# A change to a kernel

A Trainium2 kernel in raw Bass. Each change is traced through the code before it is run; then its result is given, and at the end why.

## The inputs

The reference program's inputs, by name, type and shape:

~~~text
x: float32 [16, 128, 512]
ctx_1024: float32 [16, 2048, 512]
L0_xattn_wq: float32 [512, 512]
L0_xattn_bq: float32 [512]
L0_xattn_wk: float32 [512, 512]
L0_xattn_bk: float32 [512]
L0_xattn_wv: float32 [512, 512]
L0_xattn_bv: float32 [512]
L0_xattn_wo: float32 [512, 512]
L0_xattn_bo: float32 [512]
L0_attn_in_proj_w: float32 [2048, 512]
L0_attn_conv_w: float32 [1024, 4]
L0_attn_conv_b: float32 [1024]
L0_attn_x_proj_w: float32 [64, 1024]
L0_attn_dt_proj_w: float32 [1024, 32]
L0_attn_dt_proj_b: float32 [1024]
L0_attn_A_log: float32 [1024, 16]
L0_attn_D: float32 [1024]
L0_attn_out_proj_w: float32 [512, 1024]
L0_attn_mlp_w1: float32 [2048, 512]
L0_attn_mlp_b1: float32 [2048]
L0_attn_mlp_w2: float32 [512, 2048]
L0_attn_mlp_b2: float32 [512]
L0_attn_norm1_w: float32 [512]
L0_ffn_cond: float32 [4, 2048, 256]
L0_ffn_mask: float32 [4, 2048]
L0_ffn_W_shared: float32 [512, 512]
L0_ffn_W_expert: float32 [512, 512]
L0_ffn_W_gate: float32 [512, 7]
L0_ffn_bias: float32 [512]
~~~

## The kernel

This version passes the check below. Parts that the changes do not touch are left out, as marked.

~~~python
from contextlib import ExitStack
import numpy as np
import concourse.bass as bass
from concourse import mybir
F32 = mybir.dt.float32
F32R = mybir.dt.float32r
ALU = mybir.AluOpType
ACT = mybir.ActivationFunctionType
AX = mybir.AxisListType
P = 128
LN_EPS = 1e-5
RMS_EPS = 1e-6
class Chain:
    def __init__(self, eng, sem):
        self.eng, self.sem, self.base, self.n = eng, sem, 0, 0
# ... lines 16 to 24 left out
def cross_attention(nc, x, wq_t, bq, ctx_t, wk_t, wv_t, bk, bv, bo, q_dram, attn_dram, x_dram, heads, semaphores):
# ... lines 26 to 43 left out
    group = 4
# ... lines 45 to 47 left out
    with ExitStack() as ctx:
        def sb(name, shape, dt=F32):
            return ctx.enter_context(nc.sbuf_tensor(name, shape, dt))
        def sem(name):
            return semaphores.enter_context(nc.semaphore(name))
# ... lines 53 to 66 left out
        ident = sb("a_ident", [P, P])
# ... lines 68 to 84 left out
        xn = prob_sums[:]
# ... lines 86 to 109 left out
        xn_ready, turned = sem("q_xn_ready"), sem("q_turned")
# ... lines 111 to 271 left out
        def run_vector(dve):
# ... lines 273 to 277 left out
            def split_weights(n, loaded, hi, lo):
                dve.wait_ge(loaded, 16)
                raw = v_sb[:, n * chunks:(n + 1) * chunks, :]
# ... lines 281 to 324 left out
            def split_queries(i):
# ... lines 326 to 328 left out
                dve.tensor_tensor(q_lo[:], q_raw[:], q_hi[:].bitcast(F32), ALU.subtract).then_inc(q_split, 1)
# ... lines 330 to 341 left out
            def divide(i, g):
# ... lines 343 to 351 left out
                dve.tensor_tensor(out_sb[:, g, :], out_sb[:, g, :], bv_sb[:, g:g + 1].to_broadcast([P, queries]),
                                  ALU.add).then_inc(attn_ready, 1)
            def add_up(i, u):
# ... lines 355 to 359 left out
                else:
                    dve.wait_ge(summed, i * sum_units + u - 2 + 1 + 4)
                    dve.tensor_tensor(part, part, probs[:, u % 4], ALU.add).then_inc(summed, 1)
# ... lines 363 to 397 left out
            def divide_last():
# ... lines 399 to 401 left out
        def run_tensor(pe):
            pe.sem_inc(pv_done, 2)
            pe.wait_ge(ident_ready, 6)
            def turn_queries(i):
                pe.wait_ge(xn_ready, i + 1)
# ... lines 407 to 439 left out
            def project(out, products, part=None):
                steps = [(lhs(k), rhs(k)) for lhs, rhs in products for k in range(chunks)]
# ... lines 442 to 495 left out
            def score_tile(i, t):
# ... lines 497 to 508 left out
                for g in range(chunks):
                    for n, (k_part, q_part) in enumerate(((k_hi, q_hi), (k_hi, q_lo), (k_lo, q_hi))):
                        for j in range(row_tiles):
                            last = g == chunks - 1 and n == 2
# ... lines 513 to 582 left out
def mamba(nc, x, attn_dram, wo_t, w_in_t, conv_w, conv_b, w_x_t, w_dt_t, dt_b, a_log, d_skip,
# ... lines 584 to 589 left out
    chunks, inner_chunks = width // P, inner // P
    group = 2
    steps = batches // group
    T = group * seq
    pairs = inner_chunks // 2
    SG = 2
    groups = states // SG
    units = groups * pairs
    rows = rank + 2 * states
    half = inner_chunks // 2
# ... lines 600 to 618 stand in the diff
        def sb(name, shape, dt=F32):
            return ctx.enter_context(nc.sbuf_tensor(name, shape, dt))
        def psum(name, shape):
            return ctx.enter_context(nc.psum_tensor(name, shape, F32))
        def sem(name):
            return semaphores.enter_context(nc.semaphore(name))
        xn = sb("b_xn", [P, 2, group, width])
        conv_w_sb, conv_b_sb = sb("b_conv_w", [P, inner_chunks, taps]), sb("b_conv_b", [P, inner_chunks])
        a_neg, d_sb = sb("b_a", [P, inner_chunks, states]), sb("b_d", [P, inner_chunks])
        ident = sb("b_ident", [P, P])
# ... lines 629 to 650 left out
        mix = sb("b_mix", [P, group, width])
# ... lines 652 to 659 left out
        work = psum("b_work", [P, 3, 512])
# ... lines 661 to 667 left out
        xn_ready, turned, xn_t_ready = sem("b_xn_ready"), sem("b_turned_ready"), sem("b_xn_t_ready")
        x_product, tap_ready, x_taken = sem("b_x_product"), sem("b_tap_ready"), sem("b_x_taken")
# ... lines 670 to 678 left out
        dt_ready, dt_u_ready = sem("b_dt_ready"), sem("b_dt_u_ready")
# ... lines 680 to 685 left out
        out_ready, sum_ready = sem("b_out_ready"), sem("b_sum_ready")
        squared, weighted, zm_ready, zm_stored = (sem("b_squared"), sem("b_weighted"), sem("b_zm_ready"),
# ... lines 688 to 697 left out
        def x_bank(n):
            return n % 3
# ... lines 700 to 703 left out
        def wait_for_c_product(eng, i, m):
            if m in on_pool(i):
                eng.wait_ge(y_part_pool, i * len(POOL_C) + on_pool(i).index(m) + 1)
            else:
                made = [n for n in range(m + 1) if n not in on_pool(i)]
                eng.wait_ge(y_part, i * (units - len(POOL_C)) + len(made))
# ... lines 710 to 716 left out
        def run_sync(sp, store_last, wait_for_scores, load_first):
            sp.sem_inc(zm_stored, 32)
# ... lines 719 to 721 left out
            for half_k in range(2):
                wait_for_scores(half_k)
                ks = slice(half_k * chunks // 2, (half_k + 1) * chunks // 2)
                sp.dma_start(wo[:, ks], wo_v[:, ks]).then_inc(wo_loaded, 16)
# ... lines 726 to 743 left out
            def store_x1(j):
                sp.wait_ge(xn_ready, j + 1)
# ... lines 746 to 760 left out
            def body(i, par, first, last):
                j = i + 1
                if not last:
                    sp.wait_ge(dt_ready, i * 2 + 1)
# ... lines 765 to 773 left out
                else:
                    sp.wait_ge(dt_ready, i * 2 + 1)
                    sp.wait_ge(z_product, steps * pairs)
                    load_first(lambda unit: sp.wait_ge(scanned, i * units + unit + 1),
                               lambda unit: sp.wait_ge(summed, i * units + unit + 1 + 4))
                if not first:
                    sp.wait_ge(zm_ready, i)
                    sp.dma_start(zm_v[i - 1], mix[:]).then_inc(zm_stored, 16)
# ... lines 782 to 786 left out
            def finish():
                sp.wait_ge(summed, steps * units + 4)
            run_steps(sp, front, body, finish)
            def store_last_zm():
                sp.wait_ge(zm_ready, steps)
                sp.dma_start(zm_v[steps - 1], mix[:]).then_inc(zm_stored, 16)
                sp.wait_ge(x1_stored, 16 * steps)
                sp.wait_ge(zm_stored, 16 * (steps + 2))
            return store_last_zm
        WO_LOADED, X_HALF_LOADED, Z_HALF_LOADED, LOADED, OUT_LOADED = (16 * n for n in (2, 2 + chunks, chunks, 5, 2))
        def run_gpsimd(pool, in_last_step):
            pool.memset(ident[:], 0.0).then_inc(ready, 1)
# ... lines 799 to 808 left out
            def make_rstd(n, out, variance, eps, done):
                pool.tensor_tensor(out[:], variance, eps[:], ALU.add).then_inc(done, 1)
                pool.wait_ge(done, n * 2 + 1)
                pool.tensor_tensor(out[:], out[:], minus_half[:], ALU.pow).then_inc(done, 1)
            def norm_rstd(j):
# ... lines 814 to 818 left out
                pool.tensor_tensor(shift_ln[:], zeros[:, 0:group], shift_ln[:], ALU.subtract).then_inc(shift_ready, 1)
# ... lines 820 to 825 left out
            def rounding_error(j, h):
                pool.wait_ge(rounded, j * 2 + h + 1)
                pool.tensor_tensor(e_neg[h], e_neg[h], e_round[h], ALU.subtract).then_inc(low_ready, 1)
            def make_dt(j, par, h):
                pool.wait_ge(log_ready, j * 2 + h + 1)
                pool.tensor_tensor(dt_half(par, h), dt_half(par, h), e_round[h], ALU.add).then_inc(log_added, 1)
                pool.wait_ge(log_added, j * 2 + h + 1)
                pool.tensor_tensor(dt_half(par, h), dt_half(par, h), e_neg[h], ALU.add).then_inc(dt_ready, 1)
# ... lines 834 to 838 left out
            def make_dt_u(j, par, p):
                pool.wait_ge(dt_ready, j * 2 + p // 2 + 1)
# ... lines 841 to 846 left out
            def body(i, par, first, last):
                j = i + 1
                for m in range(units):
# ... lines 850 to 871 left out
                    if not last:
                        if m == POOL_RSTD:
                            norm_rstd(j)
                        if m in POOL_LOW:
                            rounding_error(j, POOL_LOW.index(m))
# ... lines 877 to 880 left out
                        in_last_step(m)
            run_steps(pool, front, body, lambda: None)
# ... lines 883 to 888 stand in the diff
                    act.activation(squares, mix[:, b, :], ACT.Square, scale=float(width) ** -0.5,
                                   accum_out=mean_sq[:, b:b + 1]).then_inc(squared, 1)
                    act.wait_ge(squared, t * group + b + 1)
            def scale_out(t):
                act.wait_ge(weighted, t + 1)
                for b in range(group):
                    ins = act.activation(mix[:, b, :], mix[:, b, :], ACT.Copy, scale=out_rstd[:, b:b + 1])
                ins.then_inc(zm_ready, 1)
            def layernorm(j, par):
                act.wait_ge(shift_ready, j * 2 + 2)
                if j >= 2:
                    act.wait_ge(sum_ready, (j - 1) * group)
# ... lines 901 to 903 left out
                ins.then_inc(xn_ready, 1)
            def take_turned(j):
                for b in range(group):
                    act.wait_ge(turned, j * group + b + 1)
                    act.copy(xn_t[:, :, b * P:(b + 1) * P],
                             work[:, b, :].rearrange("p (k t) -> p k t", t=P)).then_inc(xn_t_ready, 1)
            def tap(j, par, n):
                act.wait_ge(x_product, j * pairs + n + 1)
# ... lines 912 to 922 left out
            def take_z(j, par, n):
                act.wait_ge(z_product, j * pairs + n + 1)
                act.copy(gate[par][:, 2 * n:2 * n + 2, :],
                         work[:, z_bank(n), :].rearrange("p (c t) -> p c t", t=T)).then_inc(z_taken, 1)
# ... lines 927 to 929 left out
            def take_dbc(j, first):
# ... lines 931 to 934 left out
                act.copy(bc_rows[rank:rows, :], work[rank:rows, 0, 0:T]).then_inc(dbc_ready, 1)
            def take_t(j, par, h):
# ... lines 937 to 939 left out
                else:
                    act.wait_ge(zm_stored, (j + 1) * 16)
# ... lines 942 to 980 left out
            def body(i, par, first, last):
                j = i + 1
                for m in range(units):
# ... lines 984 to 994 left out
                    if m % (units // 2) == 0:
                        act.wait_ge(dt_ready, i * 2 + p // 2 + 1)
# ... lines 997 to 1004 left out
                    if m == ACT_LOG1:
                        log(i, 1)
                    if m == ACT_GATE:
                        silu_gate(i, par)
                    if first:
# ... lines 1010 to 1015 stand in the diff
                            scale_out(i - 1)
                    if last:
                        in_last_step(m)
                        continue
                    if m == ACT_XN:
                        layernorm(j, 1 - par)
                    if m == ACT_XN_T:
# ... lines 1023 to 1029 left out
                    if m in ACT_ABS:
                        take_t(j, 1 - par, ACT_ABS.index(m))
                    if m in ACT_EXP:
                        exp_of_abs(j, ACT_EXP.index(m))
                    if m in ACT_ROUND:
                        round_sum(j, ACT_ROUND.index(m))
                    if m == ACT_LOG0:
                        log(j, 0)
# ... lines 1038 to 1044 stand in the diff
            dve.sem_inc(y_ready, 1)
            dve.wait_ge(ready, 7)
            def add_heads(j, b, bank):
# ... lines 1048 to 1050 left out
                dve.tensor_tensor(x1[:, b, :], work[:, bank, :], x1[:, b, :], ALU.add).then_inc(x1_ready, 1)
# ... lines 1052 to 1067 left out
            def rounding_error(j, h):
                dve.wait_ge(rounded, j * 2 + h + 1)
                dve.tensor_tensor(e_neg[h], e_neg[h], e_round[h], ALU.subtract).then_inc(low_ready, 1)
            def first_dt(j, par):
                dve.wait_ge(log_ready, j * 2 + 1)
                dve.tensor_tensor(dt_half(par, 0), dt_half(par, 0), e_round[0], ALU.add).then_inc(log_added, 1)
                dve.wait_ge(log_added, j * 2 + 1)
                dve.tensor_tensor(dt_half(par, 0), dt_half(par, 0), e_neg[0], ALU.add).then_inc(dt_ready, 1)
                dve.wait_ge(dt_ready, j * 2 + 1)
# ... lines 1077 to 1079 left out
            def end_pair(i, par, p):
                dve.wait_ge(summed, i * units + (p + 1) * groups + 4)
                dve.wait_ge(gate_ready, i + 1)
# ... lines 1083 to 1096 stand in the diff
                    add_heads(j, b, 2 - b)
                divide_last()
                dve.wait_ge(x_half_loaded, X_HALF_LOADED)
# ... lines 1100 to 1107 left out
            def body(i, par, first, last):
                j = i + 1
                chain.base, chain.n = (i + 1) * FRONT_LINKS, 0
                for m in range(units):
# ... lines 1112 to 1116 left out
                    dve.tensor_tensor_scan(state, decay[:, m % 2], increments,
                                           0.0, ALU.mult, ALU.add).then_inc(scanned, 1)
# ... lines 1119 to 1123 left out
                    if m not in on_pool(i):
                        dve.wait_ge(scanned, i * units + m + 1)
                        if p == 0:
                            dve.wait_ge(bc_loaded[g], i * 32 + 32)
                        dve.tensor_tensor(drive[:, m % 4],
# ... lines 1129 to 1136 stand in the diff
                        add_heads(j, DVE_X1.index(m), 2)
                    if m in DVE_CONV:
                        convolve(j, 1 - par, DVE_CONV.index(m))
# ... lines 1140 to 1146 stand in the diff
            pe.wait_ge(wo_loaded, WO_LOADED)
            def project_heads(j, b, first):
                if b == 0:
# ... lines 1150 to 1158 left out
            def turn(j, par):
                pe.wait_ge(xn_ready, j + 1)
                if j >= 2:
                    pe.wait_ge(sum_ready, (j - 1) * group)
                for b in range(group):
                    for k in range(chunks):
                        ins = pe.transpose(work[:, b, k * P:(k + 1) * P], xn[:, par, b, k * P:(k + 1) * P], ident[:])
                    ins.then_inc(turned, 1)
            def project_in(bank, cc, col):
                for k in range(chunks):
# ... lines 1169 to 1182 stand in the diff
                        pe.wait_ge(x_taken, j * pairs + n + 2)
                    else:
                        pe.wait_ge(z_taken, j * pairs + n)
                ins = project_in(z_bank(n), cc, inner + (2 * n + cc) * P)
                if cc == 1:
# ... lines 1188 to 1194 left out
            def project_dt(j, h):
# ... lines 1196 to 1200 left out
                for c in range(half):
                    col = (h * half + c) * P
                    ins = pe.matmul(work[:, c // 2, (c % 2) * T:(c % 2 + 1) * T], w_dt[:, col:col + P],
                                    dt_low[:], start=True, stop=True)
                ins.then_inc(dt_product, 1)
            def project_out(i, par, p, last):
                pe.wait_ge(y_ready, i * pairs + p + 2)
# ... lines 1208 to 1217 stand in the diff
                for b in range(group):
                    project_heads(j, b, True)
                values_last()
# ... lines 1221 to 1227 stand in the diff
                pe.wait_ge(loaded, LOADED)
                project_x(j, par)
                for h in range(2):
                    project_dt(j, h)
                for n in range(1, pairs):
                    for cc in range(2):
                        project_in_z(j, n, cc)
            def body(i, par, first, last):
                j = i + 1
                for m in range(units):
# ... lines 1238 to 1241 left out
                    for s in range(SG):
                        ins = pe.matmul(y_ps[:], ident[:], drive[:, m % 4, s].rearrange("p c t -> p (c t)"),
                                        start=False, stop=(g == groups - 1 and s == SG - 1), skip_group_check=True)
                    ins.then_inc(summed, 1)
                    if not first and m == PE_OUT_LAST:
                        project_out(i - 1, 1 - par, pairs - 1, False)
                    if not last:
                        if m in PE_HEADS:
# ... lines 1250 to 1257 stand in the diff
                            project_dt(j, PE_DT.index(m))
                        if m in PE_IN_Z:
                            project_in_z(j, PE_IN_Z.index(m) // 2, PE_IN_Z.index(m) % 2)
                    if m in PE_OUT:
                        project_out(i, par, PE_OUT.index(m), last)
            run_steps(pe, front, body, lambda: None)
            def sum_added(eng):
                eng.wait_ge(sum_ready, steps * group)
            return lambda: project_out(steps - 1, 1, pairs - 1, True), sum_added
        return run_sync, run_gpsimd, run_scalar, run_vector, run_tensor
def feed_forward(nc, x1_dram, zm_dram, w1_t, b1, w2_t, b2, norm_w, w_gate, w_shared_t, w_expert_t, bias, out, semaphores):
    batches, _, width = x1_dram.shape
    hidden = w2_t.shape[0]
    gates = w_gate.shape[1]
    chunks, hidden_chunks = width // P, hidden // P
    group = 2
    steps = batches // group
# ... lines 1275 to 1278 left out
    piece = 2
    pieces = hidden_chunks // piece
# ... lines 1281 to 1286 stand in the diff
        def sb(name, shape, dt=F32):
            return ctx.enter_context(nc.sbuf_tensor(name, shape, dt))
        def psum(name, shape):
            return ctx.enter_context(nc.psum_tensor(name, shape, F32))
        def sem(name):
            return semaphores.enter_context(nc.semaphore(name))
        mix = sb("c_mix", [P, group, width])
        b2_sb, norm_sb, bias_sb = sb("c_b2", [P, width]), sb("c_norm", [P, width]), sb("c_bias", [P, width])
        w_g, w_g_parts = sb("c_w_g", [P, chunks, gates]), sb("c_w_g_parts", [P, chunks, 2, 8], F32R)
# ... lines 1296 to 1303 left out
        with nc.sbuf_tensor("c_w1_raw", [P, chunks, hidden], F32) as w1_raw:
            pass
        w1_lo = sb("c_w1_lo", [P, chunks, hidden], F32R)
        ident = sb("c_ident", [P, P])
# ... lines 1308 to 1312 left out
        w2_hi = sb("c_w2_hi", [P, hidden_chunks, width], F32R)
        with nc.sbuf_tensor("c_w2_raw", [P, hidden_chunks, width], F32) as w2_raw:
            pass
        w2_lo = sb("c_w2_lo", [P, hidden_chunks, width], F32R)
        w_s_hi = sb("c_w_s_hi", [P, chunks, width], F32R)
        with nc.sbuf_tensor("c_w_s_raw", [P, chunks, width], F32) as w_s_raw:
            pass
        w_s_lo = sb("c_w_s_lo", [P, chunks, width], F32R)
        w_e_hi = sb("c_w_e_hi", [P, chunks, width], F32R)
        with nc.sbuf_tensor("c_w_e_raw", [P, chunks, width], F32) as w_e_raw:
            pass
        w_e_lo = sb("c_w_e_lo", [P, chunks, width], F32R)
        with nc.sbuf_tensor("c_squares", [P, width], F32) as squares_raw:
# ... lines 1326 to 1328 left out
        with nc.sbuf_tensor("c_h", [P, 4, T], F32) as h:
# ... lines 1330 to 1340 left out
        w1_loaded = (sem("c_w1_even_loaded"), sem("c_w1_odd_loaded"))
        w2_loaded = (sem("c_w2_even_loaded"), sem("c_w2_odd_loaded"))
        consts_loaded, experts_loaded = sem("c_consts_loaded"), sem("c_experts_loaded")
        b1_loaded, w1_high = sem("c_b1_loaded"), sem("c_w1_high")
        w1_split, w2_high, w2_split = sem("c_w1_split"), sem("c_w2_high"), sem("c_w2_split")
        zm_turned, zm_hi_ready, zm_lo_ready = sem("c_zm_turned"), sem("c_zm_hi_ready"), sem("c_zm_lo_ready")
        h_product, h_ready = sem("c_h_product"), sem("c_h_ready")
        h_hi_ready, h_lo_ready = sem("c_h_hi_ready"), sem("c_h_lo_ready")
        h_used = sem("c_h_used")
        zm_biased = sem("c_zm_biased")
# ... lines 1351 to 1354 left out
        experts_high, experts_split = sem("c_experts_high"), sem("c_experts_split")
        gate_ready, gate_taken, w_g_split = sem("c_gate_ready"), sem("c_gate_taken"), sem("c_w_g_split")
# ... lines 1357 to 1372 left out
        def piece_rows(n):
            return slice(n * piece, (n + 1) * piece)
        def load_w2(sp, n):
            sp.dma_start(w2_raw[:, piece_rows(n), :], w2_v[:, piece_rows(n), :]).then_inc(w2_loaded[n % 2], 16)
# ... lines 1377 to 1387 left out
        def high_w1(act, m):
            if m in ACT_HIGH:
                n = ACT_HIGH.index(m)
                act.wait_ge(w1_loaded[n % 2], (n // 2 + 1) * 16)
                act.copy(w1_hi[:, :, piece_cols(n)], w1_raw[:, :, piece_cols(n)]).then_inc(w1_high, 1)
        def low_w1(pool, n):
            cols = piece_cols(n)
            pool.wait_ge(w1_high, n + 1)
            pool.tensor_tensor(w1_lo[:, :, cols], w1_raw[:, :, cols], w1_hi[:, :, cols].bitcast(F32),
                               ALU.subtract).then_inc(w1_split, 1)
# ... lines 1398 to 1400 left out
        def run_sync(sp, store_last_zm):
# ... lines 1402 to 1411 left out
            sp.dma_start(w_s_raw[:], w_shared_t.rearrange("(k p) o -> p k o", p=P)).then_inc(experts_loaded, 16)
            sp.dma_start(x1[:], x1_v[0]).then_inc(x1_loaded, 16)
            for dst, src in ((w_g[:], w_gate.rearrange("(k p) o -> p k o", p=P)),
                             (w_e_raw[:], w_expert_t.rearrange("(k p) o -> p k o", p=P))):
                sp.dma_start(dst, src).then_inc(experts_loaded, 16)
# ... lines 1417 to 1427 left out
            for b in range(group):
                sp.wait_ge(ffn_taken, (steps - 1) * group + b + 2)
                sp.dma_start(out_v[steps - 1, :, b], out_sb[:, b]).then_inc(out_stored, 16)
            sp.wait_ge(out_stored, 16 * (steps + group))
        CONSTS_LOADED, EXPERTS_LOADED = 3 * 16, 3 * 16
        def run_gpsimd(pool, weigh_last):
            pool.memset(ident[:], 0.0).then_inc(ready, 1)
# ... lines 1435 to 1439 left out
            pool.affine_select(out=ident[:], in_=ident[:], compare_op=ALU.not_equal, fill=1.0, base=0,
                               pattern=[[-1, P]], channel_multiplier=1).then_inc(ready, 1)
            for n in range(len(POOL_LOW), pieces):
                low_w1(pool, n)
            def low_w2(n):
                rows = piece_rows(n)
                pool.wait_ge(w2_high, n + 1)
                pool.tensor_tensor(w2_lo[:, rows, :], w2_raw[:, rows, :], w2_hi[:, rows, :].bitcast(F32),
                                   ALU.subtract).then_inc(w2_split, 1)
            low_w2(0)
            low_w2(1)
# ... lines 1451 to 1456 stand in the diff
                        ks = slice(2 * n, 2 * n + 2)
                        pool.wait_ge(experts_high, 2 * e + n + 1)
                        pool.tensor_tensor(lo[:, ks, :], raw[:, ks, :], hi[:, ks, :].bitcast(F32),
                                           ALU.subtract).then_inc(experts_split, 1)
            def make_rstd(n, out, variance, eps, done, at=slice(0, group)):
                pool.tensor_tensor(out[:, at], variance, eps[:, at], ALU.add).then_inc(done, 1)
# ... lines 1463 to 1472 left out
            def body(t, par, first, last):
                pool.wait_ge(consts_loaded, CONSTS_LOADED)
                pool.wait_ge(zm_turned, (t + 1) * group)
# ... lines 1476 to 1482 stand in the diff
                pool.wait_ge(squared, (t + 1) * group)
                make_rstd(t, rms_rstd, mean_sq[:], eps_rms, rms_ready)
# ... lines 1485 to 1487 left out
        def run_scalar(act, take_last_squares, scale_last):
# ... lines 1489 to 1494 left out
            def take_squares(t):
                for b in range(group):
                    act.wait_ge(mix_ready, t * group + b + 1 + group)
                    act.activation(squares, mix[:, b, :], ACT.Square, scale=float(width) ** -0.5,
                                   accum_out=mean_sq[:, b:b + 1]).then_inc(squared, 1)
                    act.wait_ge(squared, t * group + b + 1)
            def take_xf(t):
                for b in range(group):
                    act.wait_ge(xf_turned, t * group + b + 1)
                    cols, turned = slice(b * P, (b + 1) * P), turned_ps[:, b, :].rearrange("p (k t) -> p k t", t=P)
                    act.copy(xf_hi[:, :, cols], turned).then_inc(xf_hi_ready, 1)
            def exponentials(t):
                act.wait_ge(logits_ready, t + 1)
                for b in range(group):
# ... lines 1509 to 1514 stand in the diff
            def body(i, par, first, last):
                for m in range(hidden_chunks):
                    act.wait_ge(h_product, i * hidden_chunks + m + 1)
                    act.wait_ge(h_used, i * hidden_chunks + m + 1)
# ... lines 1519 to 1526 stand in the diff
                    if m == ACT_XF:
                        take_xf(i - 1)
                    if m == ACT_EXP:
                        exponentials(i - 1)
                if not last:
                    take_zm(i + 1)
            def tail(t):
                take_squares(t)
                take_xf(t)
                for b in range(group):
                    act.wait_ge(logits_ready, t + b + 1)
                    act.activation(exps[:, b, :], top[:, b, :], ACT.Exp, bias=neg_top[:, b:b + 1],
# ... lines 1539 to 1545 stand in the diff
            dve.sem_inc(ffn_taken, 1)
            dve.wait_ge(ready, 6)
            TAIL_LINKS = group + 11
# ... lines 1549 to 1566 stand in the diff
                    dve.wait_ge(zm_hi_ready, i * group + b + 1)
                    dve.tensor_tensor(zm_lo[:, :, cols], turned_ps[:, b, :].rearrange("p (k t) -> p k t", t=P),
                                      zm_hi[:, :, cols].bitcast(F32), ALU.subtract).then_inc(zm_lo_ready, 1)
            def split_h(i, m):
                n = i * hidden_chunks + m
# ... lines 1572 to 1575 left out
                dve.tensor_tensor(h_lo[:, m % 4, :], h[:, m % 4, :], h_hi[:, m % 4, :].bitcast(F32),
                                  ALU.subtract).then_inc(h_lo_ready, 1)
            def add_mlp(t, par):
                dve.wait_ge(h_used, (t + 1) * hidden_chunks + 4)
                dve.wait_ge(ffn_taken, t * group + 1)
                dve.wait_ge(zm_biased, t + 1)
                for b in range(group):
                    dve.tensor_tensor(mix[:, b, :], acc[:, b, :], zm[:, par, b, :], ALU.add).then_inc(mix_ready, 1)
            def make_x2(t):
# ... lines 1585 to 1590 left out
                dve.tensor_tensor(mix[:], mix[:], x1[:], ALU.add).then_inc(x2_ready, 1)
# ... lines 1592 to 1609 left out
            def split_xf(t, b):
                cols = slice(b * P, (b + 1) * P)
                dve.wait_ge(xf_hi_ready, t * group + b + 1)
                dve.tensor_tensor(xf_lo[:, :, cols], turned_ps[:, b, :].rearrange("p (k t) -> p k t", t=P),
                                  xf_hi[:, :, cols].bitcast(F32), ALU.subtract).then_inc(xf_lo_ready, 1)
# ... lines 1615 to 1626 left out
            def weigh(t):
# ... lines 1628 to 1631 left out
                chain(dve.tensor_reduce(two_sum[:], two[:], AX.X, ALU.add))
                chain(dve.reciprocal(two_sum[:], two_sum[:]))
                chain(dve.tensor_tensor(two[:], two[:], two_sum[:].unsqueeze(2).to_broadcast([P, group, 2]), ALU.mult))
                chain(dve.tensor_reduce(token_weight[:], two[:], AX.X, ALU.add))
            def finish(t, b):
                dve.wait_ge(ffn_ready, t * group + b + 1)
                chain(dve.scalar_tensor_tensor(out_sb[:, b, :], experts_ps[:, 1, :], token_weight[:, b:b + 1],
                                               mix[:, b, :], ALU.mult, ALU.add))
# ... lines 1640 to 1659 stand in the diff
                        dve.wait_ge(consts_loaded, CONSTS_LOADED)
                    if m == DVE_X2:
                        make_x2(i - 1)
# ... lines 1663 to 1676 left out
            def tail(t, par):
                ones = [slice(b, b + 1) for b in range(group)]
                def add(b):
                    dve.wait_ge(h_used, (t + 1) * hidden_chunks + 4 - (2 if b == 0 else 0))
                    dve.wait_ge(ffn_taken, t * group + 1)
                    dve.wait_ge(zm_biased, t + 1)
                    dve.tensor_tensor(mix[:, b, :], acc[:, b, :], zm[:, par, b, :], ALU.add).then_inc(mix_ready, 1)
                def sum_up(b):
# ... lines 1685 to 1688 left out
                    dve.tensor_tensor(mix[:, b, :], mix[:, b, :], x1[:, b, :], ALU.add).then_inc(x2_ready, 1)
# ... lines 1690 to 1694 left out
                def normalise(b):
                    dve.wait_ge(rstd_ready, (t + b) * 2 + 2)
                    dve.wait_ge(out_stored, t * 16 + 16)
                    dve.tensor_scalar(xf[:, b, :], mix[:, b, :], moments[:, b, 0:1], rstd[:, b:b + 1],
                                      ALU.subtract, ALU.mult).then_inc(xf_ready, 1)
# ... lines 1700 to 1721 left out
                def finish_one(b):
# ... lines 1723 to 1727 left out
                    dve.tensor_tensor(out_sb[:, b, :], out_sb[:, b, :], shared_ps, ALU.add).then_inc(ffn_taken, 1)
# ... lines 1729 to 1747 left out
        def run_tensor(pe, project_last_out, sum_added):
# ... lines 1749 to 1759 left out
            def first_product(i, m, first):
                if m == 0:
                    pe.wait_ge(zm_lo_ready, (i + 1) * group)
                if first and m % piece == 0:
                    pe.wait_ge(w1_split, m // piece + 1)
                pe.wait_ge(h_ready, i * hidden_chunks + m + 1)
# ... lines 1766 to 1771 left out
            def second_product(i, m, first):
# ... lines 1773 to 1776 left out
                if first and m % piece == 0:
                    pe.wait_ge(w2_split, m // piece + 1)
                pe.wait_ge(h_lo_ready, i * hidden_chunks + m + 1 + 4)
# ... lines 1780 to 1791 left out
            def gate(t):
                pe.wait_ge(w_g_split, GATES_READY)
# ... lines 1794 to 1840 left out
            def tail(t):
                def last_products(b):
                    for m in range(hidden_chunks - LAG, hidden_chunks):
                        pe.wait_ge(h_lo_ready, t * hidden_chunks + m + 1 + 4)
# ... lines 1845 to 1874 left out
                def experts_rest(b):
                    shared_ps, expert_ps = tail_banks(b)
                    products(expert_ps, b, ((xf_lo, w_e_hi),), False, True).then_inc(ffn_ready, 1)
# ... lines 1878 to 1893 left out
def perceiver_layer(nc, i, out):
# ... lines 1895 to 1897 left out
    x_dram = nc.dram_tensor("x_scratch", (batches, seq, width), F32).ap()
    attn_dram = nc.dram_tensor("attn_scratch", heads_shape, F32).ap()
    x1_dram = nc.dram_tensor("x1_scratch", (batches, seq, width), F32).ap()
    zm_dram = nc.dram_tensor("zm_scratch", (batches, seq, width), F32).ap()
    with ExitStack() as semaphores:
# ... lines 1903 to 1905 left out
        state_space = mamba(nc, x_dram, attn_dram, i["xattn_wo"], i["in_proj_w"], i["conv_w"], i["conv_b"],
                            i["x_proj_w"], i["dt_proj_w"], i["dt_proj_b"], i["A_log"], i["D"], i["out_proj_w"],
                            i["norm1_w"], x1_dram, zm_dram, semaphores)
        (load_first, first_low_w1, high_w1), mlp = feed_forward(
            nc, x1_dram, zm_dram, i["mlp_w1"], i["mlp_b1"], i["mlp_w2"], i["mlp_b2"], i["norm1_w"], i["W_gate"],
            i["W_shared"], i["W_expert"], i["bias"], out, semaphores)
        block = semaphores.enter_context(nc.Block())
        @block.sync
        def _(sp):
            store_last, wait_for_scores = attention[0](sp)
            store_last_zm = state_space[0](sp, store_last, wait_for_scores,
# ... lines 1917 to 1919 left out
        def _(pool):
            attention[1](pool)
            weigh_last = state_space[1](pool, lambda m: first_low_w1(pool, m))
            mlp[1](pool, weigh_last)
        @block.scalar
        def _(act):
            attention[2](act)
            take_last_squares, scale_last = state_space[2](act, lambda m: high_w1(act, m), attention[5])
            mlp[2](act, take_last_squares, scale_last)
# ... lines 1929 to 1936 stand in the diff
            project_last_out, sum_added = state_space[4](pe, values_last)
            mlp[4](pe, project_last_out, sum_added)
# ... lines 1939 to 1968 left out
~~~

## The check

Each version is built for the chip and then run in the instruction-level simulator with its race detector on. The run must end, and the outputs must be finite and agree with the reference within bounds. A version can fail by a data race, a semaphore race, a deadlock, NaN or inf, wrong values, a read of memory that it has not written, or a refusal by the build. The simulator fills memory that was never written with NaN and refuses most reads of bytes that still belong to an earlier tile. The race detector takes semaphore waits and drains, with what follows from them, as order. Queue order serves between TensorE's matmuls and transposes, except in the row-tile case below; on another engine it does not order a compute instruction's write after an earlier compute instruction's read, whatever the distance. It also counts as data races, when nothing orders them, two engines on one PSUM bank and 32-partition quadrant, reads included; two matmuls from different row tiles of one tiling mode into one bank and quadrant; and two Pool instructions in which different Q7 cores both read or both write the same 16 partitions, the cores being counted from each operand's start partition. A wait on an engine's compute instruction covers its earlier compute instructions. Most reads of SBUF or PSUM bytes last written under another tensor's name are refused, padding included.

## Change 1, to the kernel above

~~~diff
--- before.py
+++ after.py
@@ -600,19 +600,21 @@
     LAST_PAIR_AT = units - groups
     assert seq == P and inner_chunks == 2 * chunks == 8 and rows == 64 and pairs == 4 and taps == 4
     assert steps % 2 == 0 and rank % 32 == 0
-    PE_HEADS, PE_OUT_LAST, PE_TURN, PE_IN_X, PE_X, PE_DT = (0, 2), 3, 6, (8, 9, 10, 12), 16, (18, 21)
+    PE_HEADS, PE_OUT_LAST, PE_TURN, PE_X, PE_DT = (0, 2), 3, 5, 16, (18, 21)
+    PE_IN_X = (5, 7, 8, 8, 9, 9, 12, 12)
     PE_IN_Z, PE_OUT = (13, 14, 15, 17, 22, 23, 25, 26), (27, 29, 31)
-    POOL_DT_U1, POOL_DT_H1, POOL_DT_U2, POOL_DT_U3, POOL_RSTD, POOL_OUT = 0, 3, 6, 8, 5, 11
+    POOL_DT_U1, POOL_DT_H1, POOL_DT_U2, POOL_DT_U3, POOL_RSTD, POOL_OUT = 0, 3, 6, 8, 7, 11
     POOL_LOW = (26, 31)
     POOL_DT_H0 = 30
-    ACT_LOG1, ACT_SQUARES, ACT_XN, ACT_XN_T, ACT_SCALE, ACT_TAP, ACT_U = 1, 8, 7, 9, 13, (11, 12, 14, 16), 17
+    ACT_LOG1, ACT_SQUARES, ACT_XN, ACT_XN_T, ACT_SCALE, ACT_TAP, ACT_U = 1, 8, 6, 7, 13, (11, 12, 14, 16), 17
     ACT_Z, ACT_DBC, ACT_ABS, ACT_EXP = (18, 20, 26, 29), 19, (22, 25), (23, 28)
     ACT_ROUND, ACT_LOG0, ACT_GATE = (24, 30), 27, 4
     ACT_FIRST_Z = (0, 1, 2)
-    DVE_SUM, DVE_X1, DVE_CONV = 5, (2, 4), (11, 12, 13, 15)
+    DVE_X1, DVE_CONV = (2, 4), (11, 12, 13, 15)
+    ACT_TAKE_OUT = 6
     Y_BEGIN = (2, 10, 18, 26)
     LATE_GROUPS = 3
-    POOL_C, POOL_C_LAST = (10, 11, 12, 17, 19), (9, 12, 26, 28)
+    POOL_C, POOL_C_LAST = (10, 11, 12, 14, 17, 19), (9, 12, 26, 28)
     C_BEHIND = 2
     bc_dram = nc.dram_tensor("bc_scratch", (steps, 2 * states, T), F32).ap()
     with ExitStack() as ctx:
@@ -883,6 +885,13 @@
             return lambda: weigh_out(steps - 1)
         def run_scalar(act, in_last_step, attention_done):
             act.wait_ge(ready, 7)
+            def take_out(t, last):
+                act.wait_ge(zm_stored, t * 16 + 32)
+                if not last:
+                    act.wait_ge(dt_ready, t * 2 + 4)
+                for b in range(group):
+                    act.wait_ge(out_ready, t * group + b + 1)
+                    act.copy(mix[:, b, :], work[:, b, :]).then_inc(sum_ready, 1)
             def take_squares(t):
                 for b in range(group):
                     act.wait_ge(sum_ready, t * group + b + 1)
@@ -1010,6 +1019,8 @@
                         if m in ACT_FIRST_Z:
                             take_z(i, par, 1 + ACT_FIRST_Z.index(m))
                     else:
+                        if m == ACT_TAKE_OUT:
+                            take_out(i - 1, False)
                         if m == ACT_SQUARES:
                             take_squares(i - 1)
                         if m == ACT_SCALE:
@@ -1038,7 +1049,10 @@
                     if m in ACT_Z:
                         take_z(j, 1 - par, ACT_Z.index(m))
             run_steps(act, front, body, lambda: None)
-            return lambda: take_squares(steps - 1), lambda: scale_out(steps - 1)
+            def take_last():
+                take_out(steps - 1, True)
+                take_squares(steps - 1)
+            return take_last, lambda: scale_out(steps - 1)
         FRONT_LINKS = group + pairs * (taps - 2)
         def run_vector(dve, divide_last):
             chain = Chain(dve, dve_order)
@@ -1083,14 +1097,6 @@
                 pair = slice(2 * p, 2 * p + 2)
                 dve.tensor_tensor(gate[par][:, pair, :], y_ps[:].rearrange("p (c t) -> p c t", t=T),
                                   gate[par][:, pair, :], ALU.mult).then_inc(y_ready, 1)
-            def add_input(t, par, last):
-                dve.wait_ge(zm_stored, t * 16 + 32)
-                dve.wait_ge(xn_ready, t + 1)
-                if not last:
-                    dve.wait_ge(dt_ready, t * 2 + 4)
-                for b in range(group):
-                    dve.wait_ge(out_ready, t * group + b + 1)
-                    dve.tensor_tensor(mix[:, b, :], work[:, b, :], xn[:, par, b, :], ALU.add).then_inc(sum_ready, 1)
             def front(j, par):
                 chain.base, chain.n = 0, 0
                 for b in range(group):
@@ -1129,8 +1135,6 @@
                                           decay[:, m % 2].rearrange("p (n c t) -> p n c t", c=2, t=T),
                                           bc[:, g, 1].unsqueeze(2).to_broadcast([P, SG, 2, T]),
                                           ALU.mult).then_inc(y_part, 1)
-                    if not first and m == DVE_SUM:
-                        add_input(i - 1, 1 - par, False)
                     if last:
                         continue
                     if m in DVE_X1:
@@ -1140,7 +1144,6 @@
                 if not last:
                     assert chain.n == FRONT_LINKS, chain.n
             run_steps(dve, front, body, lambda: end_pair(steps - 1, 1, pairs - 1))
-            return lambda: add_input(steps - 1, 1, True)
         def run_tensor(pe, values_last):
             pe.sem_inc(summed, 4)
             pe.wait_ge(ready, 7)
@@ -1169,14 +1172,14 @@
                     ins = pe.matmul(work[:, bank, cc * T:(cc + 1) * T], w_in[:, k, col:col + P],
                                     xn_t[:, k, :], start=(k == 0), stop=(k == chunks - 1))
                 return ins
-            def project_in_x(j, n):
-                if n == 0:
+            def project_in_x(j, n, cc):
+                if n == 0 and cc == 0:
                     pe.wait_ge(xn_t_ready, (j + 1) * group)
-                if n == 3:
+                if n == 3 and cc == 0:
                     pe.wait_ge(x_taken, j * pairs + 1)
-                for cc in range(2):
-                    ins = project_in(x_bank(n), cc, (2 * n + cc) * P)
-                ins.then_inc(x_product, 1)
+                ins = project_in(x_bank(n), cc, (2 * n + cc) * P)
+                if cc == 1:
+                    ins.then_inc(x_product, 1)
             def project_in_z(j, n, cc):
                 if cc == 0:
                     if n < 2:
@@ -1208,10 +1211,13 @@
                 if p == 0:
                     pe.wait_ge(out_loaded, OUT_LOADED)
                     pe.wait_ge(t_taken, (i + (1 if last else 2)) * 2)
-                for b in range(group):
+                    pe.wait_ge(xn_ready, i + 1)
+                for b in range(group):
+                    if p == 0:
+                        pe.matmul(work[:, b, :], ident[:], xn[:, par, b, :], start=True, stop=False)
                     for c in (2 * p, 2 * p + 1):
                         ins = pe.matmul(work[:, b, :], gate[par][:, c, b * P:(b + 1) * P], w_out[:, c, :],
-                                        start=(c == 0), stop=(c == inner_chunks - 1))
+                                        start=False, stop=(c == inner_chunks - 1))
                     if p == pairs - 1:
                         ins.then_inc(out_ready, 1)
             def front(j, par):
@@ -1221,7 +1227,8 @@
                 turn(j, par)
                 pe.wait_ge(x_half_loaded, X_HALF_LOADED)
                 for n in range(pairs):
-                    project_in_x(j, n)
+                    for cc in range(2):
+                        project_in_x(j, n, cc)
                 pe.wait_ge(z_half_loaded, Z_HALF_LOADED)
                 for cc in range(2):
                     project_in_z(j, 0, cc)
@@ -1250,8 +1257,9 @@
                             project_heads(j, PE_HEADS.index(m), False)
                         if m == PE_TURN:
                             turn(j, 1 - par)
-                        if m in PE_IN_X:
-                            project_in_x(j, PE_IN_X.index(m))
+                        for n, unit in enumerate(PE_IN_X):
+                            if unit == m:
+                                project_in_x(j, n // 2, n % 2)
                         if m == PE_X:
                             project_x(j, 1 - par)
                         if m in PE_DT:
@@ -1281,6 +1289,7 @@
     assert gates == 7 and steps % 2 == 0
     PE_TURN, PE_GATE, PE_SHARED, PE_EXPERT = 6, 8, (9, 12), (11, 13)
     ACT_SQUARES, ACT_XF, ACT_EXP, ACT_SCALE = 1, 7, 10, 2
+    ACT_EXPERTS = (12, 13, 14, 15)
     ACT_HIGH, POOL_LOW, LATE = (8, 9, 10, 11, 12, 13, 14, 15), (14, 17, 20, 23), 25
     DVE_ADD, DVE_X2, DVE_XF, DVE_LOW, DVE_GATE, DVE_WEIGHTS, DVE_OUT = 0, 3, 5, 7, 9, 11, (11, 14)
     with ExitStack() as ctx:
@@ -1451,6 +1460,12 @@
             weigh_last()
             for n in range(2, pieces):
                 low_w2(n)
+            def clear_gate():
+                pool.memset(w_g_parts[:].bitcast(F32), 0.0).then_inc(w_g_split, 1)
+            def low_gate():
+                pool.wait_ge(w_g_split, 2)
+                pool.tensor_tensor(w_g_parts[:, :, 1, 0:gates], w_g[:], w_g_parts[:, :, 0, 0:gates].bitcast(F32),
+                                   ALU.subtract).then_inc(w_g_split, 1)
             def low_experts():
                 for e, (raw, hi, lo) in enumerate(((w_s_raw, w_s_hi, w_s_lo), (w_e_raw, w_e_hi, w_e_lo))):
                     for n in range(2):
@@ -1476,7 +1491,9 @@
                 pool.tensor_tensor(zm[:, par], zm[:, par], b2_sb[:].unsqueeze(1).to_broadcast([P, group, width]),
                                    ALU.add).then_inc(zm_biased, 1)
                 if first:
+                    clear_gate()
                     low_experts()
+                    low_gate()
                 if last:
                     tail(t)
                     return
@@ -1509,6 +1526,17 @@
                     ins = act.activation(exps[:, b, :], top[:, b, :], ACT.Exp, bias=neg_top[:, b:b + 1],
                                          accum_out=exp_sum[:, b:b + 1])
                 ins.then_inc(exp_ready, 1)
+            def high_w2(n):
+                act.wait_ge(w2_loaded[n % 2], (n // 2 + 1) * 16)
+                act.copy(w2_hi[:, piece_rows(n), :], w2_raw[:, piece_rows(n), :]).then_inc(w2_high, 1)
+            def high_expert(n):
+                act.wait_ge(experts_loaded, EXPERTS_LOADED)
+                raw, hi = ((w_s_raw, w_s_hi), (w_e_raw, w_e_hi))[n // 2]
+                ks = slice(n % 2 * 2, n % 2 * 2 + 2)
+                act.copy(hi[:, ks, :], raw[:, ks, :]).then_inc(experts_high, 1)
+            def high_gate():
+                act.wait_ge(w_g_split, 1)
+                act.copy(w_g_parts[:, :, 0, 0:gates], w_g[:]).then_inc(w_g_split, 1)
             take_zm(0)
             take_last_squares()
             act.wait_ge(b1_loaded, 16)
@@ -1519,8 +1547,14 @@
                     act.activation(h[:, m % 4, :], ring[:, m % 2, 0:T], ACT.Gelu,
                                    bias=b1_sb[:, m:m + 1]).then_inc(h_ready, 1)
                     if first:
+                        if m % piece == 0 and m // piece + 2 < pieces:
+                            high_w2(m // piece + 2)
                         if m == ACT_SCALE:
                             scale_last()
+                        if m in ACT_EXPERTS:
+                            high_expert(ACT_EXPERTS.index(m))
+                        if m == ACT_EXPERTS[-1]:
+                            high_gate()
                         continue
                     if m == ACT_SQUARES:
                         take_squares(i - 1)
@@ -1539,7 +1573,7 @@
                                    accum_out=exp_sum[:, b:b + 1]).then_inc(exp_ready, 1)
             run_steps(act, body)
             tail(steps - 1)
-        def run_vector(dve, add_last_input):
+        def run_vector(dve):
             chain = Chain(dve, dve_order)
             dve.sem_inc(h_lo_ready, 4)
             dve.sem_inc(mix_ready, group)
@@ -1549,18 +1583,6 @@
             def high_w2(n):
                 dve.wait_ge(w2_loaded[n % 2], (n // 2 + 1) * 16)
                 dve.tensor_copy(w2_hi[:, piece_rows(n), :], w2_raw[:, piece_rows(n), :]).then_inc(w2_high, 1)
-            def high_experts():
-                dve.wait_ge(experts_loaded, EXPERTS_LOADED)
-                for raw, hi in ((w_s_raw, w_s_hi), (w_e_raw, w_e_hi)):
-                    for n in range(2):
-                        dve.tensor_copy(hi[:, 2 * n:2 * n + 2, :], raw[:, 2 * n:2 * n + 2, :]).then_inc(experts_high, 1)
-            def split_gate():
-                dve.memset(w_g_parts[:].bitcast(F32), 0.0).then_inc(w_g_split, 1)
-                dve.wait_ge(w_g_split, 1)
-                dve.tensor_copy(w_g_parts[:, :, 0, 0:gates], w_g[:]).then_inc(w_g_split, 1)
-                dve.wait_ge(w_g_split, 2)
-                dve.tensor_tensor(w_g_parts[:, :, 1, 0:gates], w_g[:], w_g_parts[:, :, 0, 0:gates].bitcast(F32),
-                                  ALU.subtract).then_inc(w_g_split, 1)
             def split_zm(i):
                 for b in range(group):
                     cols = slice(b * P, (b + 1) * P)
@@ -1640,20 +1662,14 @@
                 dve.tensor_tensor(out_sb[:, b, :], out_sb[:, b, :], experts_ps[:, 0, :], ALU.add
                                   ).then_inc(ffn_taken, 1)
             split_zm(0)
-            add_last_input()
-            for n in range(2):
-                high_w2(n)
+            high_w2(0)
+            high_w2(1)
             def body(i, par, first, last):
                 if not first:
                     chain.base, chain.n = (i - 1) * TAIL_LINKS, 0
                 for m in range(hidden_chunks):
                     split_h(i, m)
                     if first:
-                        if m % piece == 0 and m // piece + 2 < pieces:
-                            high_w2(m // piece + 2)
-                        if m == hidden_chunks - 1:
-                            high_experts()
-                            split_gate()
                         continue
                     if m == DVE_ADD:
                         add_mlp(i - 1, 1 - par)
@@ -1929,8 +1945,8 @@
         @block.vector
         def _(dve):
             divide_last = attention[3](dve)
-            add_last_input = state_space[3](dve, divide_last)
-            mlp[3](dve, add_last_input)
+            state_space[3](dve, divide_last)
+            mlp[3](dve)
         @block.tensor
         def _(pe):
             values_last = attention[4](pe)
~~~

### Trace

1. The diff, hunk by hunk.
   - Constants: turn 6→5, x projection split into 8 halves (5,7,8,8,9,9,12,12), `POOL_RSTD` 5→7, `ACT_XN` 7→6, `ACT_XN_T` 9→7, `ACT_TAKE_OUT = 6`, unit 14 added to `POOL_C`.
   - `take_out` on ACT: reads `work` banks 0 and 1, writes `mix`, increments `sum_ready`. It runs at m=6 and in `take_last`.
   - `add_input` leaves DVE with its waits on `zm_stored`, `xn_ready`, `dt_ready`, `out_ready`.
   - `project_in_x` takes `cc`.
   - `project_out` p=0 adds `ident` times `xn` with start=True and waits on `xn_ready`.
   - Phase C: `clear_gate`, `low_gate` on Pool; `high_w2` for n≥2, `high_expert`, `high_gate` on ACT; DVE keeps only `high_w2(0)` and `high_w2(1)`. Semaphores: `w2_high`, `experts_high`, `w_g_split`.

2. Residual through the matmul. For b=0, bank 0: `ident` matmul start=True over 512 columns, then c=0,1 start=False, later p=1..3 start=False, the stop at c=7. That is one group per bank, and start clears the bits of that bank only. The operands are fp32 in SBUF and the output is PSUM, which is legal. Slot: `project_out(i, par, 0)` reads `xn[:, par]`, the slot the removed code read as `1 - par` from body i+1. Before it, `pe.wait_ge(t_taken, (i + 2) * 2)` still frees the banks.

3. Is `xn` overwritten before PE reads it? `layernorm(j)` waits `sum_ready >= (j-1)*group`. `take_out(j-2)` increments it after `out_ready`, which PE raises after p=3, and matmuls complete in program order. The read at p=0 is covered.

4. `take_out` writes `mix`. For t=0 it waits `zm_stored` 32 (the initial `sem_inc`); for t=1, 48, which is the store of zm 0. `dt_ready >= t*2+4` is the end of step t+1's dt, carried over from the old code. In the last call t=steps-1 waits 16*(steps+1), met by the store of step steps-2. `take_squares` then waits on `sum_ready` from its own engine. The waits moved with the write.

5. Does the earlier turn deadlock? PE stops at m=5 in `turn`, waiting for `xn_ready` from ACT m=6. ACT m=6 needs `out_ready` (PE m=3, already passed) and `shift_ready` from Pool m=7. If Pool unit 7 reuses a slot of four, it needs unit 3 summed, also passed; its exact lines are left out. Then `project_in_x(j,0,0)` at m=5 waits `xn_t_ready`, made at ACT m=7. Reuse of `decay` slot 1 needs unit 5's product, which DVE makes without PE. PE has already incremented `summed` for unit 5. The printed lines show no cycle.

6. Banks. `turn` writes banks 0 and 1 after `sum_ready >= (j-1)*group`, so after ACT's copies. x n=0 fills bank 0 in halves at m=5 and m=7, and `x_product` rises at cc=1 only; the second start clears bits of a finished group. n=3 reuses bank 0 at m=12 after `x_taken`, from DVE m=11. n=2 writes bank 2 at m=9, long after DVE's `add_heads` read at m=4, ordered through `xn_ready`.

7. Gate weights. Pool's memset makes `w_g_split` 1, ACT waits 1 and makes 2, Pool waits 2 and makes 3. The chain is total. `w_g` arrives under `experts_loaded`, which ACT waits at 48 in `high_expert` before `high_gate`; Pool inherits that through value 2. `experts_high` now has one incrementer, ACT, at m=12..15. Pool blocks in `low_experts` until then, as it did behind DVE's m=15.

8. `w2_high`. Formerly DVE made all eight increments in order. Now DVE makes n=0 and 1, and ACT makes n=2..7: `act.copy(w2_hi[:, piece_rows(n), :], ...).then_inc(w2_high, 1)`. Pool waits `pool.wait_ge(w2_high, n + 1)`: 1 for piece 0, 2 for piece 1. Can ACT's first increment arrive before DVE's two?
   - ACT reaches `high_w2(2)` at m=0, after `h_product >= 1`. PE's `first_product(0, 0)` waits `zm_lo_ready >= 2`, which DVE raises at the end of `split_zm(0)`.
   - DVE's `high_w2(0)` and `high_w2(1)` come after `split_zm(0)`. Nothing printed makes ACT wait for them.
   - `scale_last` would give an order, since `weigh_last` follows Pool's `low_w2(1)`. But it sits at m=2, after `high_w2(2)` at m=0 and `high_w2(3)` at m=2.
   - The remaining gate is `w2_loaded[0] >= 32` for piece 2. The SP lines that issue that load are left out. A wait there for only the first `w2_high` would still leave DVE's second increment and ACT's first unordered, so Pool's wait for 2 could be met by either.

9. Consequence. `w2_high >= 2` can be met by ACT's piece 2, and Pool would then subtract a `w2_hi` piece DVE has not written. The Trainium skill's architecture page says engines run in parallel and synchronise only through semaphores, so DVE and ACT have no order of their own. On a typical schedule DVE probably finishes first, but the detector judges order rather than luck.

10. Remaining places. DVE's `high_w2(0)` no longer follows `out_ready`. If `w2_hi` covers phase B's `gate` or `w_out`, PE's last `project_out` could still be reading there; the allocations are left out. If SP loaded piece 2 only after `store_last_zm`, ACT m=0 would block its own `scale_last` at m=2 and hang; those lines are left out too.

11. Weighing. The state-space half closes on `sum_ready`, `out_ready` and `dt_ready`. The fault on printed lines is `w2_high`, now incremented by two engines without an order while Pool waits on counts 1 and 2. The overlap of `w2_hi` and the load order are only possibilities. The forecast is a semaphore race, unless an unseen SP wait for both DVE increments orders them.

Verdict before the run: it fails with a semaphore race (chance of passing: 29 in 100).

### Result

The version failed with a semaphore race.

~~~text
SemaphoreRace: Activation (I-4557) increments semaphore 223:c_w2_high from 2 to 3 and is not ordered after Pool (I-1679)'s wait for it >= 2, which can be met by DVE (I-7935) (incremented it to 2) and also by this update: on hardware the wait may pass after either.
~~~

## Trying a fix

Steps 8 and 9 found this: I-4557 is ACT's `high_w2(2)`, I-7935 DVE's `high_w2(1)`, I-1679 Pool's wait in `low_w2(1)`. As long as it is made on `w2_high`, ACT's update must follow both DVE increments. `w_g_split` and `experts_high` need no such cure.

~~~diff
--- before.py
+++ after.py
@@ -1528,4 +1528,5 @@
                 ins.then_inc(exp_ready, 1)
             def high_w2(n):
+                act.wait_ge(w2_high, 2)
                 act.wait_ge(w2_loaded[n % 2], (n // 2 + 1) * 16)
                 act.copy(w2_hi[:, piece_rows(n), :], w2_raw[:, piece_rows(n), :]).then_inc(w2_high, 1)
~~~

ACT now increments `w2_high` only after both DVE increments, so Pool's waits for 1 and 2 count DVE pieces alone. From 3 on, ACT is the only incrementer. DVE's two copies need nothing from ACT beyond `take_zm(0)`, so no cycle shows in the printed lines. The remaining risk is a fault in a later part of the feed-forward half, such as an overlap or the moved gate split, that the stop hid. Chance of passing: 80 in 100.

The patched version passed the check.

The pass confirms the order and shows no second fault; the patched version was not run on a chip. It cures the fault: `act.wait_ge(w2_high, 2)` keeps the moved copies on ACT and gives up only the overlap of ACT's piece 2, and of the ACT work queued behind it, with DVE's piece 1. That no cycle arises rested partly on left-out load lines, because DVE's copies also wait for `w2_loaded`. No other printed place needs mending.

## Why change 1 failed

The rule is the checker's: an increment that a wait for at least a count did not count is safe when it is ordered after the wait, or after the increments that the wait counted. Before the change DVE made every increment of `w2_high` in piece order, so each count named its pieces.

On a chip, engines run in parallel and only semaphores order them, as the Trainium skill's architecture page says. Pool could then subtract a `w2_hi` piece not yet written, so the harm is real if ACT overtakes DVE. Whether it would in practice is not run, and left-out load lines bear on it.

The trace in hindsight. Steps 8 and 9 decided it, and for Pool's wait for 2 they hold. Step 8's eight increments are not printed as a number, but the printed lines agree with them: `ACT_EXPERTS` ends at m=15, so `hidden_chunks` is at least 16 and `pieces` at least 8, and the eight entries of `ACT_HIGH` each raise `w1_high` once, while Pool's `low_w1` for the last piece waits for `pieces`. The finding does not rest on the number. Step 5 rested partly on left-out slot lines, and step 10 on left-out allocations and loads. The patched version's pass, with those parts unaltered, settles both of step 10's doubts and step 5's deadlock doubt for the checker; on a chip, not run.

To carry over. When part of a counted sequence moves to another engine, check every wait on its semaphore: if the new engine's increment is ordered neither after a wait for a lower count nor after the increments which that wait counted, that count no longer names which pieces are done.
